# A change to a kernel

A Trainium2 kernel in raw Bass. Each change is traced through the code before it is run; then its result is given, and at the end why.

## The inputs

From the reference program:

~~~python
kernel_name = 'mk_gnn_resnorm_d4_gnn_r16_47c2c6'
~~~

The reference program's inputs, by name, type and shape:

~~~text
x: float32 [12500, 128]
src: int32 [200000]
dst: int32 [200000]
edge_type_8: int32 [200000]
edge_weight: float32 [200000]
L0_gnn_W1: float32 [128, 256]
L0_gnn_W2: float32 [256, 128]
L1_gnn_weight: float32 [4, 128, 128]
L1_gnn_w_comp: float32 [8, 4]
L1_gnn_root_weight: float32 [128, 128]
L1_gnn_bias: float32 [128]
L2_gnn_W: float32 [128, 128]
L2_gnn_b: float32 [128]
L3_gnn_W: float32 [128, 128]
L3_gnn_att_src: float32 [8, 16]
L3_gnn_att_dst: float32 [8, 16]
L3_gnn_bias: float32 [128]
~~~

## The kernel

This version passes the check below. Parts that the changes do not touch are left out, as marked.

~~~python
import numpy as np
from contextlib import ExitStack
import concourse.bass as bass
from concourse import mybir
F32 = mybir.dt.float32
I32 = mybir.dt.int32
BF16 = mybir.dt.bfloat16
ALU = mybir.AluOpType
ACT = mybir.ActivationFunctionType
AX = mybir.AxisListType
P = 128
N = 12500
E = 200000
D = 128
HID = 256
RELS, BASES = 8, 4
HEADS, CH = 8, 16
# ... lines 18 to 29 left out
TILES = -(-N // P)
BT = 7
BW = BT * P
NB = TILES // BT
assert NB * BT == TILES and NB % 2 == 0
TAIL = N - (TILES - 1) * P
NPAD = (TILES + 1) * P
ROW5 = D + HEADS
SW = 2 * P
SJ = 7
SG = -(-N // (SW * SJ))
AW = SG * SJ
GC = 27
# ... lines 43 to 45 left out
GB = -(-(-(-E // P)) // GC)
assert GB % 2 == 0 and (GB + 1) * GC <= EC and AW * SW <= NPAD and AW <= P
CELLS = SG * GB * SJ
# ... lines 49 to 57 left out
FK = 5
FN = FG * AW
# ... lines 60 to 64 left out
BIG = 1.0e30
# ... lines 66 to 68 left out
ME, DEN, STW = 0, 8, 16
AD = 32
AHEAD = 3
def gnn_kernel(nc, x, src, dst, edge_type_8, edge_weight, W1, W2, Vb, w_comp, root, bias1,
# ... lines 73 to 75 left out
    with ctx:
        def sb(name, shape, dt=F32):
            return ctx.enter_context(nc.sbuf_tensor(name, shape, dt))
        def sem(name):
            if name not in sems:
                sems[name] = ctx.enter_context(nc.semaphore(name))
            return sems[name]
        gcn_table = nc.dram_tensor("gcn_table", (NPAD, D), F32, kind="Internal").ap()
        rel_table = nc.dram_tensor("rel_table", (TILES * P * RELS, D), F32, kind="Internal").ap()
        hyp_table = nc.dram_tensor("hyp_table", (TILES * P, D), F32, kind="Internal").ap()
        att_table = nc.dram_tensor("att_table", (TILES * P, ROW5), F32, kind="Internal").ap()
        rows0 = nc.dram_tensor("rows0", (NPAD, D), F32, kind="Internal").ap()
        xparts = nc.dram_tensor("xparts", (TILES * P, 3 * D), BF16, kind="Internal").ap()
# ... lines 89 to 94 left out
        acc = sb("acc", [P, NPAD])
        state = sb("state", [P, NPAD])
# ... lines 97 to 122 left out
        small = sb("small", [P, 16])
        eps_t = sb("eps_t", [P, 1])
# ... lines 125 to 137 left out
        bias3_s = sb("bias3_s", [P, D])
        ring_flat = ring[:, :, :, :].rearrange("p a k f -> p (a k f)")
        blocks = ring_flat[:, 0:4 * BW].rearrange("p (a w) -> p a w", w=BW)
        stage = blocks[:, 0:2, :]
        xblk = blocks[:, 2:4, :]
        xT = sel[:, :, :, :].rearrange("p a k j -> p (a k j)")[:, 0:2 * BW].rearrange(
            "p (a w) -> p a w", w=BW)
        tout = sb("tout", [P, 2, RELS * D])
        sq = sb("sq", [P, BW])
        bn = sb("bn", [P, 2, BT, 6])
        mv = sb("mv", [P, 2, BT, 2])
        sd = sb("sd", [P, 2, BT])
        rstd = sb("rstd", [P, 2, BT])
        rown = sb("rown", [P, 6, TILES])
        psum = ctx.enter_context(nc.psum_tensor("psum", [P, 8, 512], F32))
        def pblk(u):
            return psum[:, 2 * u:2 * u + 2, :].rearrange("p b c -> p (b c)")[:, 0:BW]
# ... lines 155 to 158 left out
        class Chain:
# ... lines 160 to 170 left out
            def need(self, n):
                self.eng.wait_ge(self.sem, self.off + n)
            def loop(self, it, per):
                self.off, self.per, self.n = it * per, per, 0
            def end(self):
                assert self.n == self.per, (self.n, self.per)
        for name in ("load", "copied", "made", "fin", "dve", "pe", "act", "pool", "issued",
                     "slot", "staged", "g0", "g1", "g2", "g3", "g4", "g5", "g6", "selected", "added",
                     "h1", "h1r", "proj", "projused", "tstored0", "tstored1",
                     "xin0", "xin1", "summed", "rowsT", "var", "sdev", "normed", "stored0",
                     "xTready", "xTfree", "saved", "tA", "tB",
                     "onehot", "prod", "packed", "resid", "inrank", "slotted", "weighed", "ranked", "counts", "cntb", "tbuilt",
                     "tsaved", "fcode", "parts", "hi", "rest", "mid", "gat", "scat", "reach", "picked",
                     "got", "sent", "closed", "natsum", "din0", "din1",
                     "winread", "winT", "targets", "fac", "rowcopy", "selT", "selTc", "atedge", "logit",
# ... lines 186 to 229 left out
            def _(act):
                padded = sem("stored0")
                act.dma_start(rows0[0:N, :], x).then_inc(padded, 16)
                act.wait_ge(sem("act"), 1)
                act.dma_start(rows0[N:NPAD - P, :], acc[0:NPAD - P - N, 0:D]).then_inc(padded, 16)
                for table in (rows0, gcn_table):
                    act.dma_start(table[NPAD - P:NPAD, :], acc[:, 0:D]).then_inc(padded, 16)
                act.wait_ge(sem("load"), 12 * 16)
                act.wait_ge(sem("copied"), 26 * 16)
                act.wait_ge(padded, 4 * 16)
# ... lines 240 to 386 left out
                    def _(pool):
                        pool.memset(acc[:, half:NPAD], 0.0)
                @block.vector
                def _(dve):
                    c = Chain(dve, "dve")
                    if clear_acc:
                        c(nc.vector.memset(acc[:, 0:half], 0.0))
                    c(nc.vector.memset(wround[:, :], 0.0))
                    if positions:
                        c(nc.vector.tensor_scalar(small[:, 2:3], slow[:, :], -BIG, None, ALU.mult))
                        c(nc.vector.tensor_scalar(startT[:, :], startT[:, :], small[:, 2:3], None,
                                                  ALU.min))
                        c(nc.vector.tensor_scalar(lastT[:, :], lastT[:, :], slow[:, :], None, ALU.max))
            fence()
        def gather_engines(block, table, list_T, width, more=0):
# ... lines 402 to 404 left out
                                     ).then_inc(sem("staged"), 1)
# ... lines 406 to 408 left out
                    pool.wait_ge(sem("staged"), n + 1)
                    pool.sem_inc(sem("issued"), 1)
# ... lines 411 to 428 left out
                def _(act):
                    with act.Fori(0, NG // RING) as it:
                        for u in range(RING):
                            stage_index(it * RING + u, u, act)
# ... lines 433 to 482 left out
        def tiles(ap, f=D):
            return ap.rearrange("p (t f) -> p t f", f=f)
# ... lines 485 to 488 left out
        after = [2 * CELLS]
# ... lines 490 to 576 left out
                def _(pe):
                    nc.tensor.matmul(psum[:, 1, 0:FN], first[:, :], dstT[:, 0:FN * FK:FK],
                                     start=True, stop=True)
                    nc.tensor.matmul(psum[:, 0, 0:GB], first[:, :], dstT[:, 0:GB * GC:GC],
                                     start=True, stop=True).then_inc(sem("pe"), 1)
# ... lines 582 to 804 left out
                def _(act):
                    for q in range(0, CT + FT, 4):
                        m = min(4, CT + FT - q)
                        act.wait_ge(sem("tbuilt"), q // 4 + 1)
                        nc.scalar.activation(rows_b[:, q * P:(q + m) * P], psum[:, q // 4 % 2, 0:m * P],
                                             ACT.Copy).then_inc(sem("tsaved"), 1)
                @block.sync
                def _(sp):
                    sp.wait_ge(sem("tsaved"), -(-(CT + FT) // 4))
                    for to, t, m in ((drow, 0, CT), (srow, CT, FT)):
                        sp.dma_start(to.rearrange("(t p s) -> p t s", p=P, s=P),
                                     rows_b[:, t * P:(t + m) * P].rearrange("p (t s) -> p t s", s=P)
                                     ).then_inc(sem("stored0"), 16)
                    sp.wait_ge(sem("made"), 4)
                    sp.dma_start(run_tabs, ahead).then_inc(sem("stored0"), 16)
                    sp.wait_ge(sem("stored0"), 48)
# ... lines 821 to 829 left out
                    sp.sem_inc(sem("stored0"), 32)
                    def load(b, u):
                        sp.wait_ge(sem("parts"), b + 1)
                        sp.dma_start(tiles(xblk[:, u, :]), rows_of(table, b)).then_inc(sem(f"xin{u}"), 16)
                    def keep(b, u):
                        sp.wait_ge(sem("parts"), b + 3)
                        sp.dma_start(xparts[bass.ds(b * BW, BW), :].rearrange("(t p) c -> p t c", p=P),
                                     parts[u].rearrange("p i t f -> p t i f")
                                     ).then_inc(sem("stored0"), 16)
# ... lines 839 to 846 left out
                    sp.wait_ge(sem("stored0"), (NB + 2) * 16)
                @block.scalar
                def _(act):
                    with act.Fori(0, NB // 2) as it:
                        for u in range(2):
                            b = it * 2 + u
                            act.wait_ge(sem(f"xin{u}"), it * 16 + 16)
                            act.wait_ge(sem("stored0"), b * 16 + 16)
                            nc.scalar.activation(parts[u][:, 0, :, :], tiles(xblk[:, u, :]), ACT.Copy
                                                 ).then_inc(sem("hi"), 1)
                            act.wait_ge(sem("rest"), b + 1)
                            nc.scalar.activation(parts[u][:, 1, :, :], tiles(part[u]), ACT.Copy
                                                 ).then_inc(sem("mid"), 1)
                @block.vector
                def _(dve):
                    dve.sem_inc(sem("parts"), 2)
# ... lines 863 to 866 left out
                            dve.wait_ge(sem("hi"), b + 1)
                            nc.vector.tensor_tensor(tiles(part[u]), tiles(xblk[:, u, :]),
                                                    parts[u][:, 0, :, :], ALU.subtract
                                                    ).then_inc(sem("rest"), 1)
                            dve.wait_ge(sem("mid"), b + 1)
                            dve.wait_ge(sem("rest"), b + 1)
                            nc.vector.tensor_tensor(parts[u][:, 2, :, :], tiles(part[u]),
                                                    parts[u][:, 1, :, :], ALU.subtract
                                                    ).then_inc(sem("parts"), 1)
# ... lines 876 to 882 left out
                    def _(dve):
                        c = Chain(dve, "dve")
                        c(nc.vector.tensor_copy(base_i[:, NG:NG + 1], wround[0:1, :]))
                        c(nc.vector.tensor_scalar(small[:, 1:2], fast[:, :], OFF, wround[:, :],
                                                  ALU.mult, ALU.add))
                        c(nc.vector.tensor_scalar(wround[:, :], wround[:, :], float(WIN), None, ALU.add))
# ... lines 889 to 892 left out
                        def _(act):
                            nc.scalar.activation(idx[:, 0, :], from_T[:, bass.ds(g * K, K)], ACT.Copy
                                                 ).then_inc(sem("staged"), 1)
                        @block.gpsimd
                        def _(pool):
                            pool.wait_ge(sem("staged"), 1)
                            for k in range(K):
                                pool.indirect_dma_start(
                                    out=ring[:, 0, k, 0:D], out_offset=None, in_=table,
                                    in_offset=bass.IndirectOffsetOnAxis(ap=idx[:, 0, k:k + 1], axis=0)
                                ).then_inc(sem("g0"), 16)
                            pool.wait_ge(sem("g0"), 16 * K)
                            pool.dma_reset(range(sem("g0").num, sem("g0").num + 1))
# ... lines 906 to 916 left out
                            dve.wait_ge(sem("summed"), 1)
# ... lines 918 to 920 left out
                        def _(pe):
                            pe.wait_ge(sem("g0"), 16 * K)
                            pe.wait_ge(sem("selected"), 1)
                            for k in range(K):
                                last = nc.tensor.matmul(psum[:, 0, 0:WIN], ring[:, 0, k, 0:D],
                                                        sel[:, 0, k, :], start=(k == 0), stop=(k == K - 1))
                            last.then_inc(sem("summed"), 1)
                    fence()
        after[0] = 2 * CELLS
# ... lines 930 to 940 left out
        def cell_pass(table):
# ... lines 942 to 945 left out
            with nc.Block() as block:
# ... lines 947 to 962 left out
                    sp.wait_ge(sem("xin0"), (LAST // 2 + 1) * 16)
# ... lines 964 to 969 left out
                                pool.wait_ge(sem("staged"), sg * GB + it * 2 + (v + 1))
                                pool.sem_inc(sem("issued"), 1)
# ... lines 972 to 1010 left out
                def _(act):
                    def stage(n, v):
                        act.wait_ge(sem("scat"), n + 1)
                        nc.scalar.activation(idx[:, v, 0:JQ], fetch[:, bass.ds(n * JQ, JQ)], ACT.Copy
                                             ).then_inc(sem("staged"), 1)
# ... lines 1016 to 1091 left out
        def forward_setup():
            rel = dstrel[:, 0:FN * FK]
            with nc.Block() as block:
                @block.sync
                def _(sp):
                    sp.dma_start(state[:, 0:2 * FC], run_tabs).then_inc(sem("load"), 16)
                    sp.wait_ge(sem("load"), 16)
                @block.tensor
                def _(pe):
                    nc.tensor.matmul(psum[:, 0, 0:FN], first[:, :], dstT[:, 0:FN * FK:FK],
                                     start=True, stop=True)
                    nc.tensor.matmul(psum[:, 1, 0:FG * FB], first[:, :], dstT[:, FE:GB * GC:GC],
                                     start=True, stop=True).then_inc(sem("pe"), 1)
# ... lines 1105 to 1123 left out
        def forward_pass(table):
# ... lines 1125 to 1132 left out
            with nc.Block() as block:
# ... lines 1134 to 1148 left out
                    sp.wait_ge(sem("xin0"), (FN + 1) * 16)
# ... lines 1150 to 1155 left out
                                pool.wait_ge(sem("staged"), q * AW + it * FU + (u + 1))
                                pool.sem_inc(sem("issued"), 1)
# ... lines 1158 to 1225 left out
                def _(act):
                    def stage(n, u):
                        act.wait_ge(sem("natsum"), n + 1)
                        nc.scalar.activation(nat_idx[u], srcT[:, bass.ds(n * FK, FK)], ACT.Copy
                                             ).then_inc(sem("staged"), 1)
# ... lines 1231 to 1242 left out
                def _(pe):
# ... lines 1244 to 1286 left out
                    with pe.Fori(0, FG) as q:
                        pe.wait_ge(sem("sent"), q + 1)
                        clear(True)
                        with pe.Fori(0, AW // FU) as it:
                            for u in range(FU):
# ... lines 1292 to 1296 left out
                                scatter(n * 2 + 1, 1)
# ... lines 1298 to 1303 stand in the diff
                def _(pe):
                    with pe.Fori(0, NB) as b:
                        pe.wait_ge(sem("h1r"), b + 1)
# ... lines 1307 to 1313 left out
                        pe.wait_ge(sem("h1r"), b + 2)
                        pe.wait_ge(sem("projused"), b + 1)
                        for t in range(BT):
                            for h in range(2):
                                last = nc.tensor.matmul(psum[:, 4 + t // 4, (t % 4) * P:(t % 4 + 1) * P],
                                                        stage[:, h, t * P:(t + 1) * P], W2s[:, h, :],
                                                        start=(h == 0), stop=(h == 1))
# ... lines 1321 to 1355 stand in the diff
                @block.sync
                def _(sp):
                    sp.sem_inc(sem("stored0"), 16)
                    def load(b, u):
                        sp.wait_ge(sem("summed"), b + 1)
                        sp.dma_start(tiles(xblk[:, u, :]), rows_of(res, b)).then_inc(sem(f"xin{u}"), 16)
                    def keep(b):
                        sp.wait_ge(sem("normed"), b + 1)
                        if store is out and isinstance(b, int) and b == NB - 1:
                            fr = tiles(acc[:, b * BW:(b + 1) * BW])
                            sp.dma_start(out[b * BW:b * BW + BW - P, :].rearrange("(t p) f -> p t f", p=P),
                                         fr[:, 0:BT - 1, :]).then_inc(sem("stored0"), 16)
                            sp.dma_start(out[b * BW + BW - P:N, :], fr[0:TAIL, BT - 1, :]
                                         ).then_inc(sem("stored0"), 16)
                        else:
                            sp.dma_start(rows_of(store, b), tiles(acc[:, bass.ds(b * BW, BW)])
                                         ).then_inc(sem("stored0"), 16)
# ... lines 1373 to 1377 left out
                            keep(it * 2 + u)
# ... lines 1379 to 1401 stand in the diff
                        pe.sem_inc(sem("rowsT"), 2)
                        with pe.Fori(0, NB // 2) as it:
                            for u in range(2):
                                b = it * 2 + u
                                pe.wait_ge(sem("staged"), b + 1)
                                pe.wait_ge(sem("summed"), b + 1)
                                for t in range(BT):
# ... lines 1409 to 1418 left out
                                    if kind == "att":
                                        last = nc.tensor.transpose(psum[:, 4 + u, t * STW:(t + 1) * STW],
                                                                   xT[0:STW, u, t * P:(t + 1) * P],
                                                                   ident[0:STW, 0:STW])
# ... lines 1423 to 1490 stand in the diff
                def blocks_of(eng, body):
                    with eng.Fori(0, NB // 2 - 1) as it:
                        body(it, 0, True)
# ... lines 1494 to 1497 left out
                def _(act):
                    def stage_block(b, u):
                        act.wait_ge(sem("rowsT"), b + 1)
                        nc.scalar.activation(stage[:, u, :], acc[:, bass.ds(b * BW, BW)], ACT.Copy
                                             ).then_inc(sem("staged"), 1)
                    def one(it, u, more):
                        b = it * 2 + u
                        cols = bass.ds(b * BW, BW)
                        if more:
                            stage_block(b + 1, 1 - u)
                        if kind == "rel":
# ... lines 1509 to 1511 left out
                            for t in range(BT):
                                n = it * (2 * BT) + (u * BT + t)
                                s = (u * BT + t) % 2
                                act.wait_ge(sem("proj"), n + 1)
                                act.wait_ge(sem(f"tstored{s}"),
# ... lines 1517 to 1522 stand in the diff
                                                 ).then_inc(sem("saved"), 1)
                    stage_block(0, 0)
                    blocks_of(act, one)
                @block.tensor
                def _(pe):
                    def transpose_block(b, u):
                        pe.wait_ge(sem("staged"), b + 1)
# ... lines 1530 to 1533 left out
                        last.then_inc(sem("rowsT"), 1)
                    def one(it, u, more):
# ... lines 1536 to 1546 left out
                                pe.wait_ge(sem("tB"), n + 1)
# ... lines 1548 to 1552 left out
                                last.then_inc(sem("proj"), 1)
                        if kind == "hyp":
                            pe.wait_ge(sem("tB"), b + 1)
# ... lines 1556 to 1559 left out
                            last.then_inc(sem("proj"), 1)
                        if kind == "att":
                            pe.wait_ge(sem("tB"), b + 1)
# ... lines 1563 to 1571 left out
                            last.then_inc(sem("proj"), 1)
                    pe.sem_inc(sem("rowsT"), 2)
# ... lines 1574 to 1576 left out
                def _(dve):
                    def xT_block(b, u):
                        dve.wait_ge(sem("rowsT"), b + 3)
                        if kind == "rel":
                            dve.wait_ge(sem("saved"), b + 1)
                        nc.vector.tensor_copy(xT[:, u, :], pblk(0)).then_inc(sem("xTready"), 1)
# ... lines 1583 to 1588 stand in the diff
                            xT_block(b + 1, 1 - u)
                        if kind == "rel":
                            for t in range(BT):
# ... lines 1592 to 1595 left out
                                dve.wait_ge(sem("proj"), n + 1)
                                dve.wait_ge(sem(f"tstored{s}"),
                                            it * (16 * BT) + ((u * BT + t) // 2 * 16 + 16))
                                nc.vector.tensor_copy(tout[:, s, 512:1024], psum[:, 5 + 2 * s, :]
                                                      ).then_inc(sem("tB"), 1)
                        if kind == "hyp":
                            dve.wait_ge(sem("proj"), b + 1)
                            dve.wait_ge(sem(f"tstored{u}"), it * 16 + 16)
                            for t in range(BT):
                                ins = nc.vector.scalar_tensor_tensor(
                                    out=tout[:, u, t * P:(t + 1) * P], in0=pblk(2)[:, t * P:(t + 1) * P],
# ... lines 1607 to 1612 stand in the diff
                            for j, m in ((0, 3), (1, 3), (2, 1)):
                                ins = nc.vector.tensor_copy(
                                    tout[:, u, 3 * j * ROW5:(3 * j + m) * ROW5],
                                    psum[:, 4 + j, 0:m * ROW5])
# ... lines 1617 to 1622 stand in the diff
                    else:
                        dve.sem_inc(sem("tB"), 1)
                    xT_block(0, 0)
                    blocks_of(dve, one)
                @block.sync
# ... lines 1628 to 1633 stand in the diff
                            if kind == "rel":
                                to = rel_table.rearrange("(n r) f -> n (r f)", r=RELS)
                                for t in range(BT):
# ... lines 1637 to 1639 left out
                                    sp.wait_ge(sem("tB"), n + 3)
                                    sp.dma_start(to[bass.ds(n * P, P), :], tout[:, s, :]
                                                 ).then_inc(sem(f"tstored{s}"), 16)
                            else:
                                sp.wait_ge(sem("tB"), b + 2)
                                w = D if kind == "hyp" else ROW5
# ... lines 1646 to 1651 stand in the diff
            fence()
        def relu_rows():
            with nc.Block() as block:
                @block.scalar
                def _(act):
                    with act.Fori(0, NB // 2) as it:
                        for u in range(2):
                            b = it * 2 + u
                            act.wait_ge(sem("rowsT"), b + 1)
                            nc.scalar.activation(stage[:, u, :], acc[:, bass.ds(b * BW, BW)], ACT.Copy
                                                 ).then_inc(sem("staged"), 1)
                @block.tensor
                def _(pe):
                    pe.sem_inc(sem("rowsT"), 2)
# ... lines 1666 to 1668 left out
                            pe.wait_ge(sem("staged"), b + 1)
                            pe.wait_ge(sem("summed"), b + 1)
# ... lines 1671 to 1673 left out
                            last.then_inc(sem("rowsT"), 1)
                @block.vector
                def _(dve):
                    dve.sem_inc(sem("summed"), 2)
                    with dve.Fori(0, NB // 2) as it:
                        for u in range(2):
                            b = it * 2 + u
                            dve.wait_ge(sem("rowsT"), b + 3)
                            nc.vector.tensor_scalar(acc[:, bass.ds(b * BW, BW)], pblk(u), 0.0, None, ALU.max
                                                    ).then_inc(sem("summed"), 1)
            fence()
        def row_factor(kind):
            with nc.Block() as block:
                @block.vector
                def _(dve):
                    c = Chain(dve, "dve")
                    with dve.Fori(0, NB) as b:
                        c.loop(b, 2)
                        blk = acc[:, bass.ds(b * BW, BW)]
# ... lines 1693 to 1699 left out
                    nc.vector.memset(small[:, 8:9], 0.0).then_inc(sem("var"), 1)
                    dve.wait_ge(sem("sdev"), 1)
# ... lines 1702 to 1712 left out
                        nc.vector.memset(small[:, 8:9], 0.0).then_inc(sem("var"), 1)
                        dve.wait_ge(sem("sdev"), 2)
# ... lines 1715 to 1725 left out
                        nc.vector.memset(small[:, 8:9], 0.0).then_inc(sem("var"), 1)
                        dve.wait_ge(sem("sdev"), 2)
                        c(nc.vector.tensor_tensor(f, y, z, ALU.mult))
                @block.scalar
                def _(act):
                    act.wait_ge(sem("var"), 1)
                    nc.scalar.activation(rown[:, 0, :], rown[:, 0, :], ACT.Sqrt).then_inc(sem("sdev"), 1)
                    act.wait_ge(sem("var"), 2)
                    nc.scalar.activation(rown[:, 2, :], rown[:, 2, :], ACT.Ln if kind == "log" else ACT.Tanh
                                         ).then_inc(sem("sdev"), 1)
            fence()
        flat = tout_flat
        def buf(width, parts=P, where="flat", dt=F32):
# ... lines 1739 to 1772 left out
        def attention_pass():
# ... lines 1774 to 1788 left out
            with nc.Block() as block:
# ... lines 1790 to 1836 left out
                    act.sem_inc(sem("issued"), 1)
# ... lines 1838 to 1853 left out
                            act.sem_inc(sem("issued"), 1)
# ... lines 1855 to 1859 left out
                            act.sem_inc(sem("issued"), 1)
# ... lines 1861 to 1867 left out
                def _(dve):
# ... lines 1869 to 1997 left out
                    with dve.Fori(0, NG // RING) as it:
                        per = 18
# ... lines 2000 to 2014 left out
                        pe.sem_inc(sem("issued"), 1)
# ... lines 2016 to 2026 left out
                        pe.sem_inc(sem("issued"), 1)
# ... lines 2028 to 2060 left out
                    pe.sem_inc(sem("issued"), 1)
# ... lines 2062 to 2072 left out
                    pe.sem_inc(sem("issued"), 1)
# ... lines 2074 to 2084 left out
                            pe.sem_inc(sem("issued"), 1)
# ... lines 2086 to 2088 left out
                            pe.sem_inc(sem("issued"), 1)
# ... lines 2090 to 2094 left out
        def small_steps(*steps):
            with nc.Block() as block:
                @block.vector
                def _(dve):
                    c = Chain(dve, "dve")
                    for step in steps:
                        c(step())
            fence()
        def attention():
            start_rounds(positions=True)
            with nc.Fori(0, rounds_w()):
                small_steps(lambda: nc.vector.memset(qround[:, :], 0.0))
                with nc.Fori(0, nc.values_load(rounds[0:1, 1:2], min_val=1, max_val=P)):
                    round_setup(0, True)
                    attention_pass()
# ... lines 2110 to 2117 stand in the diff
                gcn_dense()
        residual_norm("gcn", rows0, rows1 if layers > 1 else out)
        if layers > 1:
            project("rel")
            segment_sum(rel_table, relT, None)
            residual_norm("rel", rows1, rows2 if layers > 2 else out)
# ... lines 2124 to 2139 stand in the diff
LAYERS = 4
NAMES = ("x", "src", "dst", "edge_type_8", "edge_weight", "L0_gnn_W1", "L0_gnn_W2", "L1_gnn_weight",
# ... lines 2142 to 2156 left out
~~~

## The check

Each version is built for the chip and then run in the instruction-level simulator with its race detector on. The run must end, and the outputs must be finite and agree with the reference within bounds. A version can fail by a data race, a semaphore race, a deadlock, NaN or inf, wrong values, a read of memory that it has not written, or a refusal by the build. The simulator fills memory that was never written with NaN and refuses most reads of bytes that still belong to an earlier tile. The race detector takes semaphore waits and drains, with what follows from them, as order. Queue order serves between TensorE's matmuls and transposes, except in the row-tile case below; on another engine it does not order a compute instruction's write after an earlier compute instruction's read, whatever the distance. It also counts as data races, when nothing orders them, two engines on one PSUM bank and 32-partition quadrant, reads included; two matmuls from different row tiles of one tiling mode into one bank and quadrant; and two Pool instructions in which different Q7 cores both read or both write the same 16 partitions, the cores being counted from each operand's start partition. A wait on an engine's compute instruction covers its earlier compute instructions. Most reads of SBUF or PSUM bytes last written under another tensor's name are refused, padding included.

## Change 1, to the kernel above

~~~diff
--- before.py
+++ after.py
@@ -1298,6 +1298,18 @@
                                 in_order(n, u, q * (AW // FU * 16 * FK) + it * (16 * FK) + 16 * FK)
                         clear(False)
             fence()
+        split_parts = [state[:, 2 * CELLS + v * (3 * BW // 2):2 * CELLS + (v + 1) * (3 * BW // 2)].bitcast(BF16)
+                       .rearrange("p (t i f) -> p i t f", i=3, f=D) for v in range(2)]
+        def keep_parts(eng, b, u):
+            eng.wait_ge(sem("parts"), b + 3)
+            eng.dma_start(xparts[bass.ds(b * BW, BW), :].rearrange("(t p) c -> p t c", p=P),
+                          split_parts[u].rearrange("p i t f -> p t i f")).then_inc(sem("stored0"), 16)
+        def peeled(eng, body):
+            with eng.Fori(0, NB // 2 - 1) as it:
+                body(it, 0, True)
+                body(it, 1, True)
+            body(NB // 2 - 1, 0, True)
+            body(NB // 2 - 1, 1, False)
         def gcn_dense():
             with nc.Block() as block:
                 @block.tensor
@@ -1321,35 +1333,68 @@
                         last.then_inc(sem("proj"), 1)
                 @block.scalar
                 def _(act):
-                    act.sem_inc(sem("h1r"), 1)
-                    act.sem_inc(sem("proj"), 1)
-                    with act.Fori(0, NB) as b:
+                    def hidden(b):
                         act.wait_ge(sem("h1"), b + 1)
                         act.wait_ge(sem("proj"), b + 1)
                         for h in range(2):
                             last = nc.scalar.activation(stage[:, h, :], pblk(h), ACT.Relu)
                         last.then_inc(sem("h1r"), 1)
+                    def one(it, u, more):
+                        b = it * 2 + u
+                        if more:
+                            hidden(b + 1)
+                        act.wait_ge(sem("projused"), b + 2)
+                        act.wait_ge(sem("stored0"), b * 16 + 16)
+                        nc.scalar.activation(split_parts[u][:, 0, :, :], tiles(xT[:, u, :]), ACT.Copy
+                                             ).then_inc(sem("hi"), 1)
+                        act.wait_ge(sem("rest"), b + 1)
+                        nc.scalar.activation(split_parts[u][:, 1, :, :], tiles(xblk[:, u, :]), ACT.Copy
+                                             ).then_inc(sem("mid"), 1)
+                    act.sem_inc(sem("h1r"), 1)
+                    act.sem_inc(sem("proj"), 1)
+                    hidden(0)
+                    peeled(act, one)
                 @block.vector
                 def _(dve):
+                    def low_part(b, u):
+                        dve.wait_ge(sem("mid"), b + 1)
+                        dve.wait_ge(sem("rest"), b + 1)
+                        nc.vector.tensor_tensor(split_parts[u][:, 2, :, :], tiles(xblk[:, u, :]),
+                                                split_parts[u][:, 1, :, :], ALU.subtract
+                                                ).then_inc(sem("parts"), 1)
+                    def rows_out(it, u):
+                        dve.wait_ge(sem("proj"), it * 2 + (u + 2))
+                        dve.wait_ge(sem(f"tstored{u}"), it * 16 + 16)
+                        nc.vector.tensor_copy(xT[:, u, :], pblk(2)).then_inc(sem("projused"), 1)
+                    def one(it, u, more):
+                        b = it * 2 + u
+                        dve.wait_ge(sem("hi"), b + 1)
+                        dve.wait_ge(sem("projused"), b + 2)
+                        nc.vector.tensor_tensor(tiles(xblk[:, u, :]), tiles(xT[:, u, :]),
+                                                split_parts[u][:, 0, :, :], ALU.subtract
+                                                ).then_inc(sem("rest"), 1)
+                        if more:
+                            rows_out(it + u, 1 - u)
+                        low_part(b, u)
                     dve.sem_inc(sem("projused"), 1)
-                    with dve.Fori(0, NB // 2) as it:
-                        for u in range(2):
-                            b = it * 2 + u
-                            dve.wait_ge(sem("proj"), b + 2)
-                            dve.wait_ge(sem(f"tstored{u}"), it * 16 + 16)
-                            nc.vector.tensor_copy(xT[:, u, :], pblk(2)).then_inc(sem("projused"), 1)
+                    dve.sem_inc(sem("parts"), 2)
+                    rows_out(0, 0)
+                    peeled(dve, one)
                 @block.sync
                 def _(sp):
                     sp.sem_inc(sem("tstored0"), 16)
                     sp.sem_inc(sem("tstored1"), 16)
+                    sp.sem_inc(sem("stored0"), 32)
                     with sp.Fori(0, NB // 2) as it:
                         for u in range(2):
                             b = it * 2 + u
                             sp.wait_ge(sem("projused"), b + 2)
                             sp.dma_start(rows_of(gcn_table, b), tiles(xT[:, u, :])
                                          ).then_inc(sem(f"tstored{u}"), 16)
+                            keep_parts(sp, b, u)
                     sp.wait_ge(sem("tstored0"), NB // 2 * 16 + 16)
                     sp.wait_ge(sem("tstored1"), NB // 2 * 16 + 16)
+                    sp.wait_ge(sem("stored0"), (NB + 2) * 16)
             fence()
         def residual_norm(kind, res, store):
             with nc.Block() as block:
@@ -1379,23 +1424,32 @@
                     keep(NB - 2)
                     keep(NB - 1)
                     sp.wait_ge(sem("stored0"), NB * 16 + (32 if store is out else 16))
+                if kind == "hyp":
+                    @block.gpsimd
+                    def _(pool):
+                        pool.memset(state[0:STW, :], 0.0)
+                        pool.memset(state[AD:AD + HEADS, TILES * P:NPAD], 0.0)
                 @block.scalar
                 def _(act):
-                    with act.Fori(0, NB // 2) as it:
-                        for u in range(2):
-                            b = it * 2 + u
-                            if kind != "hyp":
-                                act.wait_ge(sem("rowsT"), b + 1)
-                                cols = bass.ds(b * BW, BW)
-                                if kind == "rel":
-                                    nc.scalar.activation(xT[:, u, :], state[:, cols], ACT.Copy)
-                                if kind == "att":
-                                    nc.scalar.activation(xT[0:STW, u, :], state[0:STW, cols], ACT.Copy)
-                                nc.scalar.activation(stage[:, u, :], acc[:, cols], ACT.Copy
-                                                     ).then_inc(sem("staged"), 1)
-                            act.wait_ge(sem("var"), b + 1)
-                            nc.scalar.activation(sd[:, u, :], mv[:, u, :, 1], ACT.Sqrt, bias=eps_t[:, :]
-                                                 ).then_inc(sem("sdev"), 1)
+                    def stage_block(b, u):
+                        act.wait_ge(sem("rowsT"), b + 1)
+                        cols = bass.ds(b * BW, BW)
+                        if kind == "rel":
+                            nc.scalar.activation(xT[:, u, :], state[:, cols], ACT.Copy)
+                        if kind == "att":
+                            nc.scalar.activation(xT[0:STW, u, :], state[0:STW, cols], ACT.Copy)
+                        nc.scalar.activation(stage[:, u, :], acc[:, cols], ACT.Copy
+                                             ).then_inc(sem("staged"), 1)
+                    def one(it, u, more):
+                        b = it * 2 + u
+                        if kind != "hyp" and more:
+                            stage_block(b + 1, 1 - u)
+                        act.wait_ge(sem("var"), b + 1)
+                        nc.scalar.activation(sd[:, u, :], mv[:, u, :, 1], ACT.Sqrt, bias=eps_t[:, :]
+                                             ).then_inc(sem("sdev"), 1)
+                    if kind != "hyp":
+                        stage_block(0, 0)
+                    peeled(act, one)
                 if kind != "hyp":
                     @block.tensor
                     def _(pe):
@@ -1423,68 +1477,75 @@
                                 last.then_inc(sem("rowsT"), 1)
                 @block.vector
                 def _(dve):
-                    per = {"gcn": 1, "rel": 1, "hyp": 1, "att": 4}[kind] + 3
+                    first_ops = {"gcn": 2, "rel": 2, "hyp": 2, "att": 5}[kind]
+                    per = first_ops + 2
+                    c = Chain(dve, "dve")
+                    def sums_and_spread(it, u):
+                        b = it * 2 + u
+                        if kind != "hyp":
+                            dve.wait_ge(sem("rowsT"), b + 3)
+                        dve.wait_ge(sem(f"xin{u}"), it * 16 + 16)
+                        blk = acc[:, bass.ds(b * BW, BW)]
+                        tile = [acc[:, bass.ds(b * BW + t * P, P)] for t in range(BT)]
+                        if kind == "gcn":
+                            c(nc.vector.tensor_tensor(blk, pblk(u), xblk[:, u, :], ALU.add))
+                        if kind == "rel":
+                            c(nc.vector.scalar_tensor_tensor(out=blk, in0=pblk(u), scalar=0.0,
+                                                             in1=xblk[:, u, :], op0=ALU.max, op1=ALU.add))
+                        if kind == "hyp":
+                            for t in range(BT):
+                                ins = nc.vector.scalar_tensor_tensor(
+                                    out=tile[t], in0=tile[t], scalar=rown[:, 1, bass.ds(b * BT + t, 1)],
+                                    in1=xblk[:, u, t * P:(t + 1) * P], op0=ALU.mult, op1=ALU.add)
+                            c(ins)
+                        if kind == "att":
+                            den = psum[:, 4 + u, 0:BT * STW].rearrange("p (t s) -> p t s", s=STW)
+                            den = den[:, :, DEN:DEN + HEADS]
+                            r = sq[:, 0:BT * HEADS]
+                            c(nc.vector.tensor_scalar(r.rearrange("p (t h) -> p t h", h=HEADS), den,
+                                                      1e-16, None, ALU.add))
+                            c(nc.vector.reciprocal(r, r))
+                            c(nc.vector.tensor_tensor(
+                                blk.rearrange("p (a c) -> p a c", c=CH),
+                                pblk(u).rearrange("p (a c) -> p a c", c=CH),
+                                r.unsqueeze(2).to_broadcast([P, BT * HEADS, CH]), ALU.mult))
+                            c(nc.vector.tensor_tensor(blk, blk, xblk[:, u, :], ALU.add))
+                            nc.vector.tensor_tensor(
+                                tiles(blk), tiles(blk),
+                                bias3_s[:, :].unsqueeze(1).to_broadcast([P, BT, D]), ALU.add
+                            ).then_inc(sem("summed"), 1)
+                        else:
+                            nc.vector.memset(small[:, 8:9], 0.0).then_inc(sem("summed"), 1)
+                        dve.wait_ge(sem("summed"), b + 3)
+                        dve.sem_inc(sem("issued"), 1)
+                        for t in range(BT):
+                            ins = nc.vector.bn_stats(out=bn[:, u, t, :], in_=tile[t])
+                        c(ins)
+                        dve.sem_inc(sem("issued"), 1)
+                        for t in range(BT):
+                            ins = nc.vector.bn_aggr(out=mv[:, u, t, :], in_=bn[:, u, t, :])
+                        ins.then_inc(sem("var"), 1)
+                    def normalise(it, u):
+                        b = it * 2 + u
+                        dve.wait_ge(sem("var"), b + 1)
+                        dve.wait_ge(sem("sdev"), b + 1)
+                        c(nc.vector.reciprocal(rstd[:, u, :], sd[:, u, :]))
+                        for t in range(BT):
+                            tile = acc[:, bass.ds(b * BW + t * P, P)]
+                            ins = nc.vector.tensor_scalar(tile, tile, mv[:, u, t, 0:1],
+                                                          rstd[:, u, t:t + 1], ALU.subtract, ALU.mult)
+                        c(ins)
+                        nc.vector.memset(small[:, 9:10], 0.0).then_inc(sem("normed"), 1)
+                    def one(it, u, more):
+                        if u == 0:
+                            c.off, c.n = it * (2 * per) + first_ops, 0
+                        if more:
+                            sums_and_spread(it + u, 1 - u)
+                        normalise(it, u)
+                        assert c.n == (u + 1) * per - (0 if more else first_ops)
                     dve.sem_inc(sem("summed"), 2)
-                    c = Chain(dve, "dve")
-                    with dve.Fori(0, NB // 2) as it:
-                        c.loop(it, 2 * per)
-                        for u in range(2):
-                            b = it * 2 + u
-                            if kind != "hyp":
-                                dve.wait_ge(sem("rowsT"), b + 3)
-                            dve.wait_ge(sem(f"xin{u}"), it * 16 + 16)
-                            blk = acc[:, bass.ds(b * BW, BW)]
-                            tile = [acc[:, bass.ds(b * BW + t * P, P)] for t in range(BT)]
-                            if kind == "gcn":
-                                c(nc.vector.tensor_tensor(blk, pblk(u), xblk[:, u, :], ALU.add))
-                            if kind == "rel":
-                                c(nc.vector.scalar_tensor_tensor(out=blk, in0=pblk(u), scalar=0.0,
-                                                                 in1=xblk[:, u, :], op0=ALU.max, op1=ALU.add))
-                            if kind == "hyp":
-                                for t in range(BT):
-                                    ins = nc.vector.scalar_tensor_tensor(
-                                        out=tile[t], in0=tile[t], scalar=rown[:, 1, bass.ds(b * BT + t, 1)],
-                                        in1=xblk[:, u, t * P:(t + 1) * P], op0=ALU.mult, op1=ALU.add)
-                                c(ins)
-                            if kind == "att":
-                                den = psum[:, 4 + u, 0:BT * STW].rearrange("p (t s) -> p t s", s=STW)
-                                den = den[:, :, DEN:DEN + HEADS]
-                                r = sq[:, 0:BT * HEADS]
-                                c(nc.vector.tensor_scalar(r.rearrange("p (t h) -> p t h", h=HEADS), den,
-                                                          1e-16, None, ALU.add))
-                                c(nc.vector.reciprocal(r, r))
-                                c(nc.vector.tensor_tensor(
-                                    blk.rearrange("p (a c) -> p a c", c=CH),
-                                    pblk(u).rearrange("p (a c) -> p a c", c=CH),
-                                    r.unsqueeze(2).to_broadcast([P, BT * HEADS, CH]), ALU.mult))
-                                c(nc.vector.tensor_tensor(blk, blk, xblk[:, u, :], ALU.add))
-                                for t in range(BT):
-                                    pass
-                            if kind == "att":
-                                nc.vector.tensor_tensor(
-                                    tiles(blk), tiles(blk),
-                                    bias3_s[:, :].unsqueeze(1).to_broadcast([P, BT, D]), ALU.add
-                                ).then_inc(sem("summed"), 1)
-                            else:
-                                nc.vector.memset(small[:, 8:9], 0.0).then_inc(sem("summed"), 1)
-                            dve.wait_ge(sem("summed"), b + 3)
-                            dve.sem_inc(sem("issued"), 1)
-                            for t in range(BT):
-                                ins = nc.vector.bn_stats(out=bn[:, u, t, :], in_=tile[t])
-                            c(ins)
-                            dve.sem_inc(sem("issued"), 1)
-                            for t in range(BT):
-                                ins = nc.vector.bn_aggr(out=mv[:, u, t, :], in_=bn[:, u, t, :])
-                            ins.then_inc(sem("var"), 1)
-                            dve.wait_ge(sem("var"), b + 1)
-                            dve.wait_ge(sem("sdev"), b + 1)
-                            c(nc.vector.reciprocal(rstd[:, u, :], sd[:, u, :]))
-                            for t in range(BT):
-                                ins = nc.vector.tensor_scalar(tile[t], tile[t], mv[:, u, t, 0:1],
-                                                              rstd[:, u, t:t + 1], ALU.subtract, ALU.mult)
-                            c(ins)
-                            nc.vector.memset(small[:, 9:10], 0.0).then_inc(sem("normed"), 1)
-                        c.end()
+                    sums_and_spread(0, 0)
+                    peeled(dve, one)
             fence()
         def project(kind):
             with nc.Block() as block:
@@ -1517,6 +1578,14 @@
                                             it * (16 * BT) + ((u * BT + t) // 2 * 16 + 16))
                                 nc.scalar.activation(tout[:, s, 0:512], psum[:, 4 + 2 * s, :], ACT.Copy
                                                      ).then_inc(sem("tA"), 1)
+                        if kind == "hyp":
+                            act.wait_ge(sem("tB"), b + 2)
+                            act.wait_ge(sem("stored0"), b * 16 + 16)
+                            nc.scalar.activation(split_parts[u][:, 0, :, :], tiles(tout[:, u, 0:BW]), ACT.Copy
+                                                 ).then_inc(sem("hi"), 1)
+                            act.wait_ge(sem("rest"), b + 1)
+                            nc.scalar.activation(split_parts[u][:, 1, :, :], tiles(xblk[:, u, :]), ACT.Copy
+                                                 ).then_inc(sem("mid"), 1)
                         if kind == "att":
                             act.wait_ge(sem("proj"), b + 1)
                             nc.scalar.activation(state[AD:AD + HEADS, cols], pblk(1)[0:HEADS, :], ACT.Copy
@@ -1583,6 +1652,12 @@
                         dve.sem_inc(sem("issued"), 1)
                         dve.wait_ge(sem("xTready"), b + 1)
                         dve.sem_inc(sem("xTfree"), 1)
+                    def low_part(b, u):
+                        dve.wait_ge(sem("mid"), b + 1)
+                        dve.wait_ge(sem("rest"), b + 1)
+                        nc.vector.tensor_tensor(split_parts[u][:, 2, :, :], tiles(xblk[:, u, :]),
+                                                split_parts[u][:, 1, :, :], ALU.subtract
+                                                ).then_inc(sem("parts"), 1)
                     def one(it, u, more):
                         b = it * 2 + u
                         if kind != "rel" and more:
@@ -1607,6 +1682,12 @@
                                     scalar=rown[:, 1, bass.ds(b * BT + t, 1)], in1=bhyp[:, :],
                                     op0=ALU.mult, op1=ALU.add)
                             ins.then_inc(sem("tB"), 1)
+                            dve.wait_ge(sem("hi"), b + 1)
+                            dve.wait_ge(sem("tB"), b + 2)
+                            nc.vector.tensor_tensor(tiles(xblk[:, u, :]), tiles(tout[:, u, 0:BW]),
+                                                    split_parts[u][:, 0, :, :], ALU.subtract
+                                                    ).then_inc(sem("rest"), 1)
+                            low_part(b, u)
                         if kind == "att":
                             dve.wait_ge(sem("proj"), b + 1)
                             dve.wait_ge(sem(f"tstored{u}"), it * 16 + 16)
@@ -1617,6 +1698,8 @@
                             ins.then_inc(sem("tB"), 1)
                     dve.sem_inc(sem("xTfree"), 1)
                     dve.sem_inc(sem("saved"), 1 if kind == "att" else 2)
+                    if kind == "hyp":
+                        dve.sem_inc(sem("parts"), 2)
                     if kind == "rel":
                         dve.sem_inc(sem("tA"), 2)
                         dve.sem_inc(sem("tB"), 2)
@@ -1628,6 +1711,8 @@
                 def _(sp):
                     sp.sem_inc(sem("tstored0"), 16)
                     sp.sem_inc(sem("tstored1"), 16)
+                    if kind == "hyp":
+                        sp.sem_inc(sem("stored0"), 32)
                     with sp.Fori(0, NB // 2) as it:
                         for u in range(2):
                             b = it * 2 + u
@@ -1646,6 +1731,10 @@
                                 to = hyp_table if kind == "hyp" else att_table
                                 sp.dma_start(rows_of(to, b), tiles(tout[:, u, 0:BT * w], w)
                                              ).then_inc(sem(f"tstored{u}"), 16)
+                                if kind == "hyp":
+                                    keep_parts(sp, b, u)
+                    if kind == "hyp":
+                        sp.wait_ge(sem("stored0"), (NB + 2) * 16)
                     each = NB // 2 * (BT if kind == "rel" else 1) * 16 + 16
                     sp.wait_ge(sem("tstored0"), each)
                     sp.wait_ge(sem("tstored1"), each)
@@ -2110,8 +2199,8 @@
                 small_steps(lambda: nc.vector.tensor_scalar(wround[:, :], wround[:, :], float(WIN), None,
                                                             ALU.add))
         edge_tables()
+        split_rows(rows0)
         for table in (rows0, gcn_table):
-            split_rows(table)
             unsorted_sum(table, dstT, srcT)
             cell_pass(table)
             if table is rows0:
@@ -2124,16 +2213,13 @@
         if layers > 2:
             row_factor("log")
             project("hyp")
-            split_rows(hyp_table)
             unsorted_sum(hyp_table, srcT, dstT)
             forward_pass(hyp_table)
             relu_rows()
             row_factor("exp")
             residual_norm("hyp", rows2, rows3 if layers > 3 else out)
         if layers > 3:
-            small_steps(lambda: nc.vector.memset(state[0:STW, :], 0.0),
-                        lambda: nc.vector.memset(state[ME:ME + HEADS, :], -BIG),
-                        lambda: nc.vector.memset(state[AD:AD + HEADS, TILES * P:NPAD], 0.0))
+            small_steps(lambda: nc.vector.memset(state[ME:ME + HEADS, :], -BIG))
             project("att")
             attention()
             residual_norm("att", rows3, out)
~~~

### Trace

1. The hunks in diff order.
 - New `split_parts` (two bf16 views of `state`), `keep_parts` (DMA to `xparts`, `stored0`) and `peeled` (loop of NB/2-1 pairs plus a peeled last pair).
 - `gcn_dense`: ACT and DVE also make hi/mid/low parts of `xT[u]`. Uses `xblk`, `split_parts`, `hi`, `rest`, `mid`, `parts`, `stored0`; banks unchanged.
 - `residual_norm`: a Pool memset of `state` for hyp; ACT stages block b+1 before the sqrt of b; DVE sums b+1 before normalising b, with new Chain offsets.
 - `project("hyp")`: splits `tout[u]` in the same way; SP stores the parts.
 - Driver: two `split_rows` calls and two memsets removed.

2. Shapes. TILES = 98, BW = 896, NB = 14, NPAD = 12672. SG = 7, GB = 58, so CELLS = 7·58·7 = 2842 and 2·CELLS = 5684. Each view is 1344 fp32 columns = 2688 bf16 = 7·3·128, ending at 5684 + 2688 = 8372, below 12672. `tout[:, u, 0:BW]` takes 896 of 1024. The parts DMA has the [128,7,384] and [128,7,3,128] sides of the old `keep`. No space is added.

3. Is `state[5684:8372]` live in the two fused blocks? `gcn_dense` works from `acc`, `stage`, `xT`. In `project`, the printed state writes are in the att arm; the rel use in `residual_norm` comes earlier. The tables that `edge_tables` reads back fill `state[:, 0:2*CELLS]` as far as `after = [2 * CELLS]` shows, and `forward_setup` loads `state[:, 0:2 * FC]` afterwards. The placement of the old `parts` is left out, so a persistent item above column 5684 cannot be excluded outright.

4. `gcn_dense`, first trips. ACT: `hidden(0)`, then one(0): `hidden(1)` waits `proj` 2, which is proj(0) over the preset 1. DVE's `rows_out(0, 0)` waits `proj` 2 and raises `projused` to 2. PE's proj(1) needs `h1r` 3 (hidden(1) done) and `projused` 2. ACT hi(0) waits `projused` 2 and `stored0` 16 (preset 32). DVE rest(0) follows `hi` 1, then `rows_out(0, 1)` waits `proj` 3. That was released by hidden(1), which ACT ran before hi(0). No cycle. Middle, b = 5: `rows_out(it + u, 1 - u)` = (3, 0), block 6, waits `proj` 8 = 6 + 2. Last, b = 13: `more` is False, so neither `hidden(14)` nor `rows_out` runs; totals agree with PE's 14 trips.

5. Does DVE overwrite something its own earlier instruction reads? `rows_out(b+2)` writes `xT[u]`, which rest(b) read: `low_part(b)` waits `rest` b+1 in between. ACT's hi(b) read is covered by DVE's `hi` wait, and the table DMA's read by `tstored{u}`. rest(b+2) writes `xblk[u]`, which `low_part(b)` read: rest(b+2) waits hi(b+2), which waits `stored0` (b+2)·16+16, hence the store of b, which waited `parts` b+3. The same path frees all three planes of `split_parts[u]`.

6. Can `stored0` be met by the wrong store? For b = 2, ACT waits 48 = 32 + 16, while stores 0 and 1 can both be in flight on SP. The Trainium skill's DMA page warns that two DMAs sharing one semaphore can fill a count early. That is a real weakness on silicon. In the check, the printed `split_rows` has the identical preset 32, identical wait `b * 16 + 16` and an identical `keep` with only the `parts` wait, and that run is accepted. Eight lines of its SP loop are left out and might hold another wait. This stays a residual risk, smaller because the accepted pattern is visibly the same on the same queue.

7. PSUM in `gcn_dense`: hidden reads banks 0–3 and PE rewrites them after `h1r`; `rows_out` reads banks 4–5 and PE rewrites them after `projused` b+1. Engines are kept apart per bank.

8. `residual_norm` Chain counts. `c(...)` takes an already issued instruction; its body is left out, and `off + n` is its target form. gcn: add 1 + bn_stats 1 = 2 = `first_ops`; att: 4 + 1 = 5; normalise adds 2. Before trip `it` the count is first_ops + it·2·per, equal to `c.off`. Asserts: u = 0 gives per, u = 1 gives 2·per, and the last gives 2·per - first_ops. All hold.

9. Does the skew deadlock? DVE: sums(0), sums(1), norm(0), sums(2), norm(1). sums(b+1) needs `rowsT` b+4, so PE needs `staged` b+2 and `summed` b+2, meaning sums(b-1). ACT stages b+1 before waiting for var(b), with `rowsT` b+2 from PE's block b-1. For b = 0 the preset 2 serves. SP's `load` waits `summed`, which precedes the normalise that its `keep` waits for. Part of SP's loop is left out, yet the `summed` threshold does not depend on norm(b). It closes without a cycle.

10. Slot reuse under the skew. bn_aggr(b+2) writes `mv[u]` after norm(b): ACT's read is closed by `sdev` b+1 and DVE's own reads by the Chain count on the final tensor_scalar. bn_stats(b+2) overwrites `bn[u]` after norm(b)'s `var` wait. ACT's sqrt(b+2) writes `sd[u]` after var(b+2), a later DVE instruction than reciprocal(b). PE refills `pblk(u)` only after `summed` b+1, so its banks 2u, 2u+1 (and 4+u for att) are not being read. `acc` block b is written only after `rowsT` b+3, behind ACT's stage read.

11. Pool memsets in the hyp block: partitions 0–15 and 32–39, disjoint, SBUF only, a legal start at 32. No other printed access in that block touches `state`. The later -BIG memset of rows 0–7 still follows the fence, so the order zero, then -BIG survives.

12. `project("hyp")`. `tB` has preset 1, so `tB` b+2 means block b. ACT stages b+1 first, releasing PE's transpose and DVE's `xT_block(b+1)`; then proj(b), `tB`, hi, rest, mid, low in turn. Before overwriting `tout[u]`, DVE has passed `hi` b+1, `rest` b+1 and `tstored{u}`. `parts` preset 2 and `stored0` preset 32 are given only for hyp. `xblk` has no other printed user here. End wait (14+2)·16 = 256 = 32 + 14·16.

13. Removed splits: every row block 0–13 is still stored to `xparts` from the same fp32 values that go to `gcn_table` or `hyp_table`, and the end waits precede the fence before `unsorted_sum`. Operands are fp32 and bf16 SBUF on DVE and ACT, as in the existing split. Values therefore match.

14. The riskiest new access is rest(b+2) overwriting `xblk[u]`, closed through `act.wait_ge(sem("stored0"), b * 16 + 16)` and the SP `parts` wait. Remaining doubts are the shared `stored0` and unseen users of `state`. No certain fault was found, so a pass is forecast.

Verdict before the run: it passes the check (chance of passing: 80 in 100).

### Result

The version failed with a semaphore race.

~~~text
SemaphoreRace: Activation (I-2972) waits for semaphore $133 stored0 >= 48, which can be met by SP (I-3106) (incremented it to 48) and also by SP (I-3124) (incremented it to 64): on hardware the wait may pass after either.
~~~

## Trying a fix

Step 6 found it: block 2's hi wait `stored0` >= 48 counts the preset and store 0 (SP I-3106), while store 1 (SP I-3124) may increment too. `keep_parts` must hold each store until its predecessor completes; this one helper also mends the hyp copy.

~~~diff
--- before.py
+++ after.py
@@ -1303,4 +1303,5 @@
         def keep_parts(eng, b, u):
             eng.wait_ge(sem("parts"), b + 3)
+            eng.wait_ge(sem("stored0"), b * 16 + 32)
             eng.dma_start(xparts[bass.ds(b * BW, BW), :].rearrange("(t p) c -> p t c", p=P),
                           split_parts[u].rearrange("p i t f -> p t i f")).then_inc(sem("stored0"), 16)
~~~

Before store b, `stored0` has been raised by 32 + 16·b in total, so the new wait asks for every earlier store and nothing later. Store 1's increment is then ordered after store 0's. For b = 0 the preset suffices, and the final 256 is unchanged. SP waits only for its own issued DMAs, so no cycle arises. Left-out users of `state`, or a fault in the skewed `residual_norm`, remain the main risk. Chance of passing: 84 in 100.

The patched version passed the check.

The pass confirms that holding each parts store until the previous one completes removes the race. It shows neither whether the message came from `gcn_dense` or from `project("hyp")` nor what a chip does, since the patched version was not run on one. The shared helper also covers `project("hyp")`, though no run tested that arm alone. Given up is the overlap of neighbouring parts stores, and with it SP's issue of the next table store during that wait.

## Why change 1 failed

A wait for a count is unsafe if an increment that it does not count can meet it in place of one that it counts; ordering that increment after the wait or after the increments that it counted rules this out. This is the rule that the message applies. The Trainium skill's DMA page gives its ground: a DMA's increments arrive engine by engine, so two DMAs in flight on one semaphore can fill a count before either is complete.

Store 1 was ordered after neither. It needs `parts` 4, which `low_part(1, 1)` gives after `mid` of block 1, and ACT has issued that before its wait for block 2. What protected the accepted `split_rows` is not printed; it likely stands in the left-out lines of its SP loop.

A chip could be harmed: ACT may overwrite `split_parts[0]` while store 0 still reads it, spoiling `xparts` (not run).

The trace in hindsight. Step 6 had the right case and the right page, then treated the fault as residual because `split_rows` has the same preset, wait and `keep`. That assumed the order of the accepted SP loop carries over. The new SP loop is fully printed, and `keep_parts(sp, b, u)` follows with no wait on an earlier parts store, so nothing there orders store 1's increment after store 0's.

Step 5 is false where it says "The same path frees all three planes of `split_parts[u]`": an early count does not show that store 0 has finished reading. Its `xblk` conclusion stands, since either store comes after `parts` 3. Step 12 passed over the same wait in `project("hyp")`, and step 14 kept the shared `stored0` as a mere doubt and still forecast a pass.

To carry over. When a wait for a count is carried into a new loop, list which increments can reach its semaphore before it passes. If one of them is not counted and can meet the wait in place of one that is, order it after the wait or after the increments that the wait counts, or give each slot its own semaphore.
